# A change to a kernel

A Trainium2 kernel in raw Bass. Each change is traced through the code before it is run; then its result is given, and at the end why.

## The inputs

From the reference program:

~~~python
kernel_name = 'mk_sandwich_d1_jaxref_r8_6a41fa'
~~~

The reference program's inputs, by name, type and shape:

~~~text
L0_attn_x: float32 [16, 256, 128]
L0_attn_w_q: float32 [128, 128]
L0_attn_b_q: float32 [128]
L0_attn_w_k: float32 [128, 128]
L0_attn_b_k: float32 [128]
L0_attn_w_v: float32 [128, 128]
L0_attn_b_v: float32 [128]
L0_attn_w_o: float32 [128, 128]
L0_attn_b_o: float32 [128]
L0_ffn_gate_w: float32 [32, 128]
L0_ffn_e_bias: float32 [32]
L0_ffn_up_w: float32 [32, 64, 128]
L0_ffn_down_w: float32 [32, 128, 64]
L0_ffn_shared_up_w: float32 [256, 128]
L0_ffn_shared_down_w: float32 [128, 256]
~~~

## The kernel

This version passes the check below. Parts that the changes do not touch are left out, as marked.

~~~python
from contextlib import ExitStack
import numpy as np
import concourse.bass as bass
from concourse import mybir
F32 = mybir.dt.float32
BF16 = mybir.dt.bfloat16
F32R = mybir.dt.float32r
I32 = mybir.dt.int32
ALU = mybir.AluOpType
ACT = mybir.ActivationFunctionType
AX = mybir.AxisListType
P = 128
NB, T, D = 16, 256, 128
H, DK = 16, 8
TH = T // P
NT = NB * TH
NBLK = H // 2
UB = NBLK // 2
NU = 2 * NB
SLOTS = 6
Q_PARTS = (0, 0, 0, 1, 1, 2)
K_PARTS = (0, 1, 2, 0, 1, 0)
QK_ROWS = SLOTS * DK
M_ROWS = 3
DIFF_ROWS = 2 * QK_ROWS + 2 * M_ROWS
RING = 4
S1_RING, S2_RING = 3, 2
SCALE = float(DK) ** -0.5
VC = 32
E, EI, GROUPS, TOPG, TOPK = 32, 64, 8, 4, 6
ROUTED_SCALE = 2.5
SI = 256
TILE = 512
NTILE = NB * T // TILE
C4 = TILE // P
RBLK = E * EI // P
FBLK = RBLK + SI // P
HRING = 4
AHEAD = 3
FIRST = TH * AHEAD
ROUTE_AT = ((3, 4, 5, 6, 7, 8, 9, 10, 11, 12, 13, 14),
            (0, 1, 2, 3, 4, 5, 6, 8, 9, 11, 12, 13))
NORM_Y_AT = ((3, 4, 5, 6), (1, 3, 4, 5))
NORM_X1_AT = ((12, 13, 14, 15), (11, 12, 13, 14))
ROUTE_FIRST = (((), (), (), (0,), (), (), (1,), ()),
               ((), (2,), (), (), (3,), (), (), (4,)),
               ((5, 6), (7,), (), (8, 9), (10, 11), (), (), ()))
PREP = (5, 8)
LAG = 3
HIGH_MASK = -(1 << 12)
CUT = TILE // P
NCUT = -(-FBLK // CUT)
CUT_BATCH = 4
EPS = 1e-5
RSQRT_MAGIC = 0x5F3759DF
LN_LINKS = 17
RT_LINKS = 38
class Link:
    def __init__(self, eng, sem, base):
        self.eng, self.sem, self.base, self.n = eng, sem, base, 0
    def __call__(self, instruction):
        self.n += 1
        instruction.then_inc(self.sem, 1)
        self.eng.wait_ge(self.sem, self.base + self.n)
def block_kernel(nc, x, wq, wk, wv, wo, bq, bk, bv, bo, gate, ebias, up, shup, down, shdown,
                 ident_f, ident_b, sel, out):
    with ExitStack() as ctx:
        def sb(name, shape, dt=F32):
            return ctx.enter_context(nc.sbuf_tensor(name, shape, dt))
        def ps(name, shape):
            return ctx.enter_context(nc.psum_tensor(name, shape, F32))
        def sem(name):
            return ctx.enter_context(nc.semaphore(name))
        q_scratch = nc.dram_tensor("q_scratch", (NB, SLOTS, 4, DK, UB, T), BF16).ap()
        k_scratch = nc.dram_tensor("k_scratch", (NB, SLOTS, 4, DK, UB, T), BF16).ap()
# ... lines 76 to 92 left out
        rs4, nm4 = sb("rs4", [P, C4]), sb("nm4", [P, C4])
        nw_v, nw_t, nw_m, nw_d, nw_h = (sb(f"nw_{n}", [P, NT]) for n in "vtmdh")
        work2, work3, work4 = ([sb(f"work{k}_{n}", [P, C4]) for n in "vtmdh"] for k in (2, 3, 4))
        tiny = sb("tiny", [P, 2])
        xn = sb("xn", [P, TH, D])
        xnT = [sb(f"xnT{i}", [P, T]) for i in range(2)]
        q_parts = [sb(f"q_parts{i}", [P, 3, T], BF16) for i in range(2)]
        k_parts = [sb(f"k_parts{i}", [P, 3, T], BF16) for i in range(2)]
        q_rest, k_rest = sb("q_rest", [P, T]), sb("k_rest", [P, T])
        qp = [sb(f"qp{i}", [P, 2, UB, T], BF16) for i in range(RING)]
        kp = [sb(f"kp{i}", [P, UB, T], BF16) for i in range(RING)]
        vv = [sb(f"vv{i}", [P, TH, H, VC]) for i in range(2)]
        mneg = [sb(f"mneg{i}", [P, TH, 2, UB]) for i in range(2)]
        m_rest, m_zero = sb("m_rest", [P, TH, 2, UB]), sb("m_zero", [P, TH, 2, UB])
        m_parts = sb("m_parts", [P, TH, 2, M_ROWS, UB], BF16)
        mT_sb = [sb(f"mT{i}", [2 * M_ROWS * UB, T], BF16) for i in range(2)]
        probs = [sb(f"probs{j}", [P, TH, 2, T]) for j in range(NBLK)]
        oT_sb = sb("oT_sb", [P, 4, T])
        o_rec = sb("o_rec", [P, TH, H])
        o_sb = sb("o_sb", [P, TH, D])
        onT = sb("onT", [P, T])
        yn = sb("yn", [P, C4, D])
        xn2 = sb("xn2", [P, C4, D])
        xT = sb("xT", [P, TILE])
        x_hi, x_lo = ([qp[i][:, part].rearrange("p a b -> p (a b)").bitcast(F32R) for i in range(2)]
                      for part in range(2))
        x_cut = kp[0][:, :, :].rearrange("p a b -> p (a b)").bitcast(F32)
        e_sb = sb("e_sb", [P, C4, E])
        score, choice = sb("score", [P, C4, E]), sb("choice", [P, C4, E])
        pair_hi, pair_lo = sb("pair_hi", [P, C4 * GROUPS, 2]), sb("pair_lo", [P, C4 * GROUPS, 2])
        g_top, g_mid, g_low = (sb(f"g_{n}", [P, C4 * GROUPS]) for n in ("top", "mid", "low"))
        g_score = sb("g_score", [P, C4, GROUPS])
        top8 = sb("top8", [P, C4, 8])
        above, need = sb("above", [P, C4, E]), sb("need", [P, C4])
        tied = [sb(f"tied{i}", [P, C4, E // 2 + E]) for i in range(3)]
        picked_g, picked = sb("picked_g", [P, C4, GROUPS]), sb("picked", [P, C4, E])
        w_sum, comb, c_rest = sb("w_sum", [P, C4]), sb("comb", [P, C4, E]), sb("c_rest", [P, C4, E])
        c_parts = sb("c_parts", [P, C4, 3, E], BF16)
        cT = [sb(f"cT{i}", [3 * E, TILE], BF16) for i in range(2)]
        r_sb = [sb(f"r{i}", [P, TILE]) for i in range(2)]
        r2_sb = [sb(f"rr{i}", [P, TILE]) for i in range(2)]
        h_ring = sb("h_ring", [P, HRING, TILE])
        h_sb = [h_ring[:, i] for i in range(HRING)]
        fT_sb = sb("fT_sb", [P, TILE])
        assert HRING * TILE == RBLK * P and TILE >= SI
        up_in = [h_ring[:, i] for i in range(NCUT - 1)] + [fT_sb[:, 0:SI]]
# ... lines 139 to 141 left out
        pS1 = [ps(f"pS1_{i}", [P, TILE]) for i in range(S1_RING)]
        pS2 = [ps(f"pS2_{i}", [P, 2, T]) for i in range(S2_RING)]
# ... lines 144 to 155 left out
        preset = sem("preset")
        ones_set = sem("ones_set")
# ... lines 158 to 171 left out
        packed = [sem(f"packed{i}") for i in range(RING)]
        v_done = sem("v_done")
        v_kept = sem("v_kept")
        s1_done = sem("s1_done")
# ... lines 176 to 180 left out
        m_packed = [sem(f"m_packed{i}") for i in range(RING)]
        s2_done = sem("s2_done")
# ... lines 183 to 204 left out
        xcut_done = sem("xcut_done")
        xhi_done = sem("xhi_done")
        xlo_done = sem("xlo_done")
# ... lines 208 to 227 left out
        N_WQK, N_WA, N_WB = 5, 5, 10
        N_PARTS = 16 * 6
        Y_ALL = NB
        block = ctx.enter_context(nc.Block())
        def x1_bank(i):
            return pX[:, :] if i < 2 else pF[(i - 1) % 2]
        def part3(eng, wait, b):
            wait(part2_done, b + 1)
            eng.tensor_tensor(q_parts[b % 2][:, 2], q_rest[:, :], q_parts[b % 2][:, 1], ALU.subtract)
            eng.tensor_tensor(k_parts[b % 2][:, 2], k_rest[:, :], k_parts[b % 2][:, 1],
                              ALU.subtract).then_inc(part3_done, 1)
        def norm_chain(eng, wait, link, st, work, rs, nm, before_write=None, fused=False):
            v, t, m, d, half = work
            even, odd = st[:, :, 0:3], st[:, :, 3:6]
# ... lines 242 to 263 left out
        def _(sp):
            xd = x.rearrange("(n p) d -> p n d", p=P)
            sp.dma_start(xbig[:, 0:TH], xd[:, 0:TH]).then_inc(xq_loaded[0], 16)
            sp.dma_start(idf[:, :], ident_f).then_inc(wqk_loaded, 16)
            sp.dma_start(wq_sb[:, :], wq).then_inc(wqk_loaded, 16)
            sp.dma_start(wk_sb[:, :], wk).then_inc(wqk_loaded, 16)
            sp.dma_start(bqk_sb[:, 0:1], bq.unsqueeze(1)).then_inc(wqk_loaded, 16)
            sp.dma_start(bqk_sb[:, 1:2], bk.unsqueeze(1)).then_inc(wqk_loaded, 16)
            sp.dma_start(xbig[:, TH:FIRST], xd[:, TH:FIRST]).then_inc(xq_loaded[1], 16)
            sp.dma_start(wv_sb[:, :], wv).then_inc(wa_loaded, 16)
            sp.dma_start(bv_sb[:, :], bv.unsqueeze(0).to_broadcast((P, D))).then_inc(wa_loaded, 16)
            sp.dma_start(idb[:, :], ident_b).then_inc(wa_loaded, 16)
            sp.dma_start(wo_sb[:, :], wo).then_inc(wa_loaded, 16)
            sp.dma_start(bo_sb[:, :], bo.unsqueeze(0).to_broadcast((P, D))).then_inc(wa_loaded, 16)
            sp.dma_start(xbig[:, FIRST:NT], xd[:, FIRST:NT]).then_inc(xq_loaded[2], 16)
            def write_parts(b):
                sp.wait_ge(part3_done, b + 1)
                for parts, which, scratch in ((q_parts[b % 2], Q_PARTS, q_scratch), (k_parts[b % 2], K_PARTS, k_scratch)):
                    s = 0
                    while s < SLOTS:
                        n = 1
                        step = which[s + 1] - which[s] if s + 1 < SLOTS else 0
                        while s + n < SLOTS and step in (0, 1) and which[s + n] - which[s + n - 1] == step:
                            n += 1
                        dst = scratch[b, s:s + n].rearrange("s u d j t -> (u d j) s t")
                        src = (parts[:, which[s]:which[s] + n, :] if n > 1 and step
                               else parts[:, which[s]:which[s] + 1, :].to_broadcast((P, n, T)))
                        sp.dma_start(dst, src).then_inc(scratch_done[b % 2], 16)
                        s += n
            def load_unit(u):
                b, half = divmod(u, 2)
                sp.wait_ge(scratch_done[b % 2], N_PARTS * (b // 2 + 1))
                if u >= RING:
                    sp.wait_ge(s2_done, TH * UB * (u - RING + 1))
                for hh in range(2):
                    rows = slice(QK_ROWS * hh, QK_ROWS * (hh + 1))
                    for dst, scratch in ((qp[u % RING][rows, hh], q_scratch), (kp[u % RING][rows], k_scratch)):
                        sp.dma_start(dst, scratch[b, :, 2 * half + hh].rearrange("s d j t -> s d (j t)")
                                     ).then_inc(packed[u % RING], 16)
            def load_max(u):
                sp.wait_ge(mT_kept, u + 1)
                for hh in range(2):
                    at, n = 2 * QK_ROWS + M_ROWS * hh, M_ROWS * UB
                    sp.dma_start(qp[u % RING][at:at + M_ROWS, hh], mT_sb[u % 2][n * hh:n * (hh + 1), :]
                                 ).then_inc(m_packed[u % RING], 16)
            write_parts(0)
            sp.wait_ge(preset, 1)
            sp.wait_ge(ones_set, 1)
            load_unit(0)
            load_unit(1)
            write_parts(1)
            load_unit(2)
            load_max(0)
            wb = [(h_ring[:, :, :].rearrange("p a (b c) -> p (a b) c", c=P), up),
                  (fT_sb[:, 0:SI].rearrange("p (b c) -> p b c", c=P), shup),
                  (gate_sb[:, :], gate), (down_sb[:, 0:RBLK], down), (down_sb[:, RBLK:FBLK], shdown), (sel_sb[:, :, :], sel)]
            wb += [(ebias_sb[:, c], ebias.unsqueeze(0).to_broadcast((P, E))) for c in range(C4)]
            assert len(wb) == N_WB
            for b in range(NB):
# ... lines 323 to 330 left out
                if 1 <= b <= 3:
                    for dst, src in wb[4 * (b - 1):4 * b]:
                        sp.dma_start(dst, src).then_inc(wb_loaded, 16)
            od = out.rearrange("(n p) d -> p n d", p=P)
            for i in range(NTILE - 1):
                sp.wait_ge(ot_done, i + 1)
                sp.dma_start(od[:, C4 * i:C4 * (i + 1)], ot[i % 2][:, :, :]).then_inc(stored[i % 2], 16)
            for half in range(2):
                sp.wait_ge(ot_last, half + 1)
                c = C4 // 2 * half
                sp.dma_start(od[:, NT - C4 + c:NT - C4 // 2 + c], ot[(NTILE - 1) % 2][:, c:c + C4 // 2]
                             ).then_inc(stored[(NTILE - 1) % 2], 16)
            sp.wait_ge(stored[0], 16 * (NTILE // 2))
            sp.wait_ge(stored[1], 16 * (NTILE // 2 + 1))
        @block.gpsimd
        def _(pool):
            nc.gpsimd.memset(tiny[:, 0:1], 0.0).then_inc(tiny_set, 1)
            for i in range(RING):
                ins = nc.gpsimd.memset(qp[i][:, :, :, :].rearrange("p a b c -> p (a b c)").bitcast(F32), 0.0)
            ins.then_inc(preset, 1)
            nc.gpsimd.memset(m_zero[:, :, :, :], 0.0)
            for i in range(3):
                nc.gpsimd.memset(tied[i][:, :, :], 0.0)
            for i in range(2):
                nc.gpsimd.memset(vv[i][:, :, :, DK + 1:VC], 0.0)
                ins = nc.gpsimd.memset(vv[i][:, :, :, DK:DK + 1], 1.0)
            ins.then_inc(preset, 1)
            def split_max(u):
                pool.wait_ge(max_done, 2 * UB * (u + 1))
                if u >= 1:
                    pool.wait_ge(mT_done, u)
                link = Link(pool, mparts_link, 3 * u)
                m, zero = mneg[u % 2], m_zero[:, :, :, :]
                link(nc.gpsimd.tensor_tensor(m_parts[:, :, :, 0], m[:, :, :, :], zero, ALU.add))
                link(nc.gpsimd.tensor_tensor(m_rest[:, :, :, :], m[:, :, :, :], m_parts[:, :, :, 0], ALU.subtract))
                link(nc.gpsimd.tensor_tensor(m_parts[:, :, :, 1], m_rest[:, :, :, :], zero, ALU.add))
                nc.gpsimd.tensor_tensor(m_parts[:, :, :, 2], m_rest[:, :, :, :], m_parts[:, :, :, 1],
                                        ALU.subtract).then_inc(mparts_done, 1)
            def norm(i, link_sem, stats_sem, st, work, rs, nm, used, ready):
                link = Link(pool, link_sem, LN_LINKS * i)
                pool.wait_ge(stats_sem, i + 1)
                norm_chain(nc.gpsimd, pool.wait_ge, link, st[:, :, :],
                           [w[:, :] for w in work], rs[:, :], nm[:, :],
                           (used, i) if i >= 1 else None).then_inc(ready, 1)
                assert link.n == LN_LINKS
            def chain_y(i):
                norm(i, ln2_link, y_stats, stats2, work2, rs2, nm2, yn_done, ln2_done)
            def chain_x1(i):
                norm(i, ln3_link, x1_stats, stats3, work3, rs3, nm3, xn2_done, ln3_done)
            def chain_f(i):
                norm(i, ln4_link, f_stats, stats4, work4, rs4, nm4, fn_done, ln4_done)
            def residual1(i):
                pool.wait_ge(yn_done, i + 1)
                xi = xbig[:, C4 * i:C4 * (i + 1)]
                nc.gpsimd.tensor_tensor(xi, xi, yn[:, :, :], ALU.add).then_inc(x1_done, 1)
            def residual2(i):
                pool.wait_ge(fn_done, i + 1)
                if i >= 2:
                    pool.wait_ge(stored[i % 2], 16 * (i // 2))
                nc.gpsimd.tensor_tensor(ot[i % 2][:, :, :], xbig[:, C4 * i:C4 * (i + 1)], fn[:, :, :],
                                        ALU.add).then_inc(ot_done, 1)
            for n, (t0, t1) in enumerate(((TH, FIRST), (FIRST, NT))):
                pool.wait_ge(ln1_stats, n + 1)
                norm_chain(nc.gpsimd, pool.wait_ge, Link(pool, ln1_rest_link, LN_LINKS * n), stats[:, t0:t1],
                           [w[:, t0:t1] for w in (nw_v, nw_t, nw_m, nw_d, nw_h)],
                           rs1[:, t0:t1], nm1[:, t0:t1]).then_inc(ln1_rest_done, 1)
            for u in range(NU):
                split_max(u)
                if u % 2 and u // 2 - 1 + AHEAD < NB:
                    part3(nc.gpsimd, pool.wait_ge, u // 2 - 1 + AHEAD)
                for i in range(2):
                    if u == 2 * PREP[i] + 2:
# ... lines 403 to 419 left out
        def _(act):
            def normalise(out_, in_, rs, nm):
                return nc.scalar.activation(out_, in_, ACT.Identity, bias=nm, scale=rs)
            def copy(out_, in_):
                return nc.scalar.activation(out_, in_, ACT.Copy)
            def norm_x(b):
                act.wait_ge(*((ln1_done, 1) if b == 0 else (ln1_rest_done, 1 if TH * b < FIRST else 2)))
                if b >= 1:
                    act.wait_ge(xnT_done, b)
                for th in range(TH):
                    t = TH * b + th
                    ins = normalise(xn[:, th], xbig[:, t], rs1[:, t:t + 1], nm1[:, t:t + 1])
                ins.then_inc(xn_done, 1)
            def keep_xnT(b):
                act.wait_ge(xnT_done, b + 1)
                if b >= 2:
                    act.wait_ge(v_done, b - 1)
                copy(xnT[b % 2][:, :], pX[:, 0:T]).then_inc(xnT_kept, 1)
            def part1(b):
                act.wait_ge(qk_done, b + 1)
                if b >= 2:
                    act.wait_ge(scratch_done[b % 2], N_PARTS * (b // 2))
                nc.scalar.activation(q_parts[b % 2][:, 0], pX[:, 0:T], ACT.Identity, bias=bqk_sb[:, 0:1])
                nc.scalar.activation(k_parts[b % 2][:, 0], pX[:, T:2 * T], ACT.Identity,
                                     bias=bqk_sb[:, 1:2]).then_inc(part1_done, 1)
            def part2(b):
                act.wait_ge(rest_done, b + 1)
                copy(q_parts[b % 2][:, 1], q_rest[:, :])
                copy(k_parts[b % 2][:, 1], k_rest[:, :]).then_inc(part2_done, 1)
            def keep_mT(u):
                act.wait_ge(mT_done, u + 1)
                if u >= 2:
                    act.wait_ge(m_packed[(u - 2) % RING], 2 * 16 * ((u - 2) // RING + 1))
                copy(mT_sb[u % 2][:, :], pXb[0:2 * M_ROWS * UB, 0:T]).then_inc(mT_kept, 1)
            def exp(b, j):
                if b >= 1:
                    act.wait_ge(pv_done, 4 * (b - 1) + j // 2 + 1)
                for sh in range(TH):
                    n = TH * (NBLK * b + j) + sh
                    act.wait_ge(s2_done, n + 1)
                    nc.scalar.activation(probs[j][:, sh], pS2[n % S2_RING][:, :, :], ACT.Exp,
                                         scale=SCALE).then_inc(exp_done, 1)
            def keep_oT(b, half):
                act.wait_ge(pv_done, 4 * b + 2 * half + 2)
                if b >= 1:
                    act.wait_ge(o_done, TH * b)
                copy(oT_sb[:, 2 * half:2 * half + 2, :], pO[:, :, :]).then_inc(oT_kept, 1)
            def keep_onT(b):
                act.wait_ge(onT_done, b + 1)
                if b >= 1:
                    act.wait_ge(y_done, b)
                copy(onT[:, :], pY[:, 0:T]).then_inc(onT_kept, 1)
            def norm_y(i, c):
                if c == 0:
                    act.wait_ge(ln2_done, i + 1)
                    if i >= 1:
                        act.wait_ge(x1_done, i)
                ins = normalise(yn[:, c], ybig[:, C4 * i + c], rs2[:, c:c + 1], nm2[:, c:c + 1])
                if c == C4 - 1:
                    ins.then_inc(yn_done, 1)
            def norm_x1(i, c):
                if c == 0:
                    act.wait_ge(ln3_done, i + 1)
                    if i >= 1:
                        act.wait_ge(x2T_done, i)
                ins = normalise(xn2[:, c], xbig[:, C4 * i + c], rs3[:, c:c + 1], nm3[:, c:c + 1])
                if c == C4 - 1:
                    ins.then_inc(xn2_done, 1)
            def keep_xT(i):
                act.wait_ge(x2T_done, i + 1)
                if i >= 1:
                    act.wait_ge(logit_done, i)
                    act.wait_ge(xlo_done, i)
                copy(xT[:, :], x1_bank(i)).then_inc(xT_kept, 1)
            def high_x(i):
                act.wait_ge(xcut_done, i + 1)
                if i >= 2:
                    act.wait_ge(up_done, FBLK * (i - 1))
                copy(x_hi[i % 2], x_cut).then_inc(xhi_done, 1)
            def high_up(c):
                act.wait_ge(wcut_done, c + 1)
                blocks = slice(CUT * c, min(CUT * (c + 1), FBLK))
                copy(up_hi[:, blocks].rearrange("p a b -> p (a b)"),
                     w_cut[:, 0:P * (blocks.stop - blocks.start)]).then_inc(whi_done, 1)
            def exp_logits(i):
                act.wait_ge(logit_done, i + 1)
                if i >= 1:
                    act.wait_ge(cparts_done, i)
                nc.scalar.activation(e_sb[:, :, :], pX[:, 0:C4 * E], ACT.Exp, scale=-1.0).then_inc(e_done, 1)
            def keep_cT(i):
                act.wait_ge(cT_done, i + 1)
                if i >= 2:
                    act.wait_ge(spread_done, RBLK * (i - 1))
                copy(cT[i % 2][:, :], pXb[0:3 * E, 0:TILE]).then_inc(cT_kept, 1)
            def relu_square(i, k):
                n = FBLK * i + k
# ... lines 516 to 522 left out
                else:
                    act.wait_ge(down_done, n - HRING + 1)
                    dst = h_sb[n % HRING]
                nc.scalar.activation(dst, r_sb[k % 2][:, :], ACT.Square).then_inc(sq_done, 1)
            def keep_fT(i):
                act.wait_ge(down_done, FBLK * (i + 1))
                if i >= 1:
                    act.wait_ge(f_done, i)
                copy(fT_sb[:, :], pF[i % 2]).then_inc(fT_kept, 1)
            def norm_f(i, c):
                if c == 0:
                    act.wait_ge(ln4_done, i + 1)
                    if i >= 1:
                        act.wait_ge(ot_done, i)
                ins = normalise(fn[:, c], pN[:, D * c:D * (c + 1)], rs4[:, c:c + 1], nm4[:, c:c + 1])
                if i == NTILE - 1:
                    ins.then_inc(fn_last, 1)
                elif c == C4 - 1:
                    ins.then_inc(fn_done, 1)
# ... lines 542 to 626 left out
        def _(dve):
            def rest(b):
                dve.wait_ge(part1_done, b + 1)
                if b >= 1:
                    dve.wait_ge(part3_done, b)
                for i, (left, parts) in enumerate(((q_rest, q_parts[b % 2]), (k_rest, k_parts[b % 2]))):
                    ins = nc.vector.scalar_tensor_tensor(out=left[:, :], in0=pX[:, T * i:T * (i + 1)],
                                                         scalar=bqk_sb[:, i:i + 1], in1=parts[:, 0],
                                                         op0=ALU.add, op1=ALU.subtract)
                ins.then_inc(rest_done, 1)
            def keep_v(b):
                dve.wait_ge(v_done, b + 1)
                if b >= 2:
                    dve.wait_ge(pv_done, 4 * (b - 1))
                nc.vector.tensor_tensor(vv[b % 2][:, :, :, 0:DK],
                                        pY[:, 0:T].rearrange("p (a h d) -> p a h d", a=TH, h=H),
                                        bv_sb[:, :].rearrange("p (h d) -> p h d", h=H).unsqueeze(1)
                                        .to_broadcast((P, TH, H, DK)),
                                        ALU.add).then_inc(v_kept, 1)
            def row_max(u, k):
                if k == 0 and u >= 2:
                    dve.wait_ge(mparts_done, u - 1)
                for hh in range(2):
                    n = 2 * (UB * u + k) + hh
                    dve.wait_ge(s1_done, n + 1)
                    nc.vector.tensor_reduce(mneg[u % 2][:, :, hh, k], pS1[n % S1_RING][:, :].rearrange("p (a s) -> p a s", a=TH),
                                            AX.X, ALU.max, negate=True).then_inc(max_done, 1)
            def norm_o(b, th):
                dve.wait_ge(o_done, TH * b + th + 1)
                o = (pX, pY)[th][:, :].rearrange("p (h c) -> p h c", c=VC)
                nc.vector.reciprocal(o_rec[:, th], o[:, :, DK]).then_inc(rec_done, 1)
                dve.wait_ge(rec_done, TH * b + th + 1)
                if b >= 1:
                    dve.wait_ge(onT_done, b)
                nc.vector.tensor_tensor(o_sb[:, th].rearrange("p (h d) -> p h d", h=H), o[:, :, 0:DK],
                                        o_rec[:, th].unsqueeze(2).to_broadcast((P, H, DK)),
                                        ALU.mult).then_inc(o_kept, 1)
            def keep_y(b):
                dve.wait_ge(y_done, b + 1)
                nc.vector.tensor_tensor(ybig[:, TH * b:TH * (b + 1)],
                                        pY[:, 0:T].rearrange("p (a e) -> p a e", a=TH),
                                        bo_sb[:, :].unsqueeze(1).to_broadcast((P, TH, D)),
                                        ALU.add).then_inc(y_kept, 1)
            def stats_y(i):
                dve.wait_ge(y_kept, 2 * (i + 1))
                if i >= 1:
                    dve.wait_ge(ln2_done, i)
                for c in range(C4):
                    ins = nc.vector.bn_stats(stats2[:, c, :], ybig[:, C4 * i + c])
                ins.then_inc(y_stats, 1)
            def stats_x1(i):
                dve.wait_ge(x1_done, i + 1)
                if i >= 1:
                    dve.wait_ge(ln3_done, i)
                for c in range(C4):
                    ins = nc.vector.bn_stats(stats3[:, c, :], xbig[:, C4 * i + c])
                ins.then_inc(x1_stats, 1)
            def stats_f(i):
                dve.wait_ge(f_done, i + 1)
                if i >= 1:
                    dve.wait_ge(ln4_done, i)
                for c in range(C4):
                    ins = nc.vector.bn_stats(stats4[:, c, :], pN[:, D * c:D * (c + 1)])
                ins.then_inc(f_stats, 1)
            PAD = E // 2
            flat = lambda i, n, s=0: tied[i][:, :, PAD - s:PAD - s + n]
            def pick_ties(link, values, n, at):
                least = top8[:, :, at - 1:at].to_broadcast((P, C4, n))
                nc.vector.tensor_tensor(above[:, :, 0:n], values, least, ALU.is_gt)
                link(nc.vector.tensor_tensor(flat(0, n), values, least, ALU.is_equal))
            def pick_need(link, n, want):
                link(nc.vector.tensor_reduce(need[:, :], above[:, :, 0:n], AX.X, ALU.add))
                link(nc.vector.tensor_scalar(need[:, :], need[:, :], -1.0, float(want), ALU.mult, ALU.add))
            def pick_prefix(link, n, steps):
                for s in steps:
                    src, dst = 0 if s == 0 else 2 - s % 2, 1 + s % 2
                    link(nc.vector.tensor_tensor(flat(dst, n), flat(src, n), flat(src, n, 1 << s), ALU.add))
            def pick_fill(link, n, steps, picked_):
                src = 2 - steps % 2
                link(nc.vector.tensor_tensor(picked_, flat(src, n), need[:, :].unsqueeze(2).to_broadcast((P, C4, n)),
                                             ALU.is_le))
                link(nc.vector.tensor_tensor(picked_, picked_, flat(0, n), ALU.mult))
                link(nc.vector.tensor_tensor(picked_, picked_, above[:, :, 0:n], ALU.add))
            def route(link, i, step):
# ... lines 711 to 756 left out
                if step == 11:
# ... lines 758 to 762 left out
                    link(nc.vector.tensor_copy(c_parts[:, :, 0], comb[:, :, :]))
                    link(nc.vector.tensor_tensor(c_rest[:, :, :], comb[:, :, :], c_parts[:, :, 0], ALU.subtract))
                    link(nc.vector.tensor_copy(c_parts[:, :, 1], c_rest[:, :, :]))
                    nc.vector.tensor_tensor(c_parts[:, :, 2], c_rest[:, :, :], c_parts[:, :, 1],
                                            ALU.subtract).then_inc(cparts_done, 1)
                    assert link.n == RT_LINKS, link.n
            def cut_x(i):
                dve.wait_ge(xT_kept, i + 1)
                if i >= 1:
                    dve.wait_ge(xhi_done, i)
                    dve.wait_ge(xlo_done, i)
                else:
                    dve.wait_ge(s2_done, TH * NBLK * (NB - 1))
                nc.vector.tensor_scalar(x_cut.bitcast(I32), xT[:, :].bitcast(I32), HIGH_MASK, None,
                                        ALU.bitwise_and).then_inc(xcut_done, 1)
                dve.wait_ge(xcut_done, i + 1)
                if i >= 2:
                    dve.wait_ge(up_done, FBLK * (i - 1))
                nc.vector.tensor_tensor(x_lo[i % 2], xT[:, :], x_cut, ALU.subtract).then_inc(xlo_done, 1)
            def cut_up(c):
                if c == 0:
                    dve.wait_ge(wb_loaded, 16 * N_WB)
                else:
                    dve.wait_ge(whi_done, c)
                    dve.wait_ge(wlo_done, c)
                blocks = slice(CUT * c, min(CUT * (c + 1), FBLK))
                bits = w_cut[:, 0:P * (blocks.stop - blocks.start)]
                nc.vector.tensor_scalar(bits.bitcast(I32), up_in[c].bitcast(I32), HIGH_MASK, None,
                                        ALU.bitwise_and).then_inc(wcut_done, 1)
                dve.wait_ge(wcut_done, c + 1)
                nc.vector.tensor_tensor(up_lo[:, blocks].rearrange("p a b -> p (a b)"), up_in[c], bits,
                                        ALU.subtract).then_inc(wlo_done, 1)
            def weigh(i, k):
                n = FBLK * i + k
                dve.wait_ge(sq_done, n + 1)
                dve.wait_ge(spread_done, RBLK * i + k + 1)
                if n >= HRING:
                    dve.wait_ge(down_done, n - HRING + 1)
                if n == 0:
                    dve.wait_ge(wlo_done, NCUT)
                nc.vector.tensor_tensor(h_sb[n % HRING], pC[k % 2], r2_sb[k % 2][:, :],
                                        ALU.mult).then_inc(h_done, 1)
            link = Link(dve, ln1_link, 0)
            for i in range(RING - 1):
                nc.vector.memset(kp[i][2 * QK_ROWS:P, :, :], 1.0)
            dve.wait_ge(xq_loaded[0], 16)
            for t in range(TH):
                ins = nc.vector.bn_stats(stats[:, t, :], xbig[:, t])
            link(ins)
            norm_chain(nc.vector, dve.wait_ge, link, stats[:, 0:TH],
                       [w[:, 0:TH] for w in (nw_v, nw_t, nw_m, nw_d, nw_h)],
                       rs1[:, 0:TH], nm1[:, 0:TH], fused=True).then_inc(ln1_done, 1)
            dve.wait_ge(xq_loaded[1], 16)
            for t in range(TH, FIRST):
                ins = nc.vector.bn_stats(stats[:, t, :], xbig[:, t])
            ins.then_inc(ln1_stats, 1)
            nc.vector.memset(kp[RING - 1][2 * QK_ROWS:P, :, :], 1.0).then_inc(ones_set, 1)
            dve.wait_ge(wqk_loaded, 16 * N_WQK)
            rest(0)
            part3(nc.vector, dve.wait_ge, 0)
            dve.wait_ge(wa_loaded, 16 * N_WA)
            dve.wait_ge(preset, 2)
            keep_v(0)
            dve.wait_ge(xq_loaded[2], 16)
            for t in range(FIRST, FIRST + NT // 3):
                nc.vector.bn_stats(stats[:, t, :], xbig[:, t])
            rest(1)
            part3(nc.vector, dve.wait_ge, 1)
            for t in range(FIRST + NT // 3, NT):
                ins = nc.vector.bn_stats(stats[:, t, :], xbig[:, t])
            ins.then_inc(ln1_stats, 1)
            rest(2)
            for u in range(2):
                for k in range(UB):
                    row_max(u, k)
            rt = Link(dve, rt_link, 0)
# ... lines 839 to 886 left out
            norm_chain(nc.vector, dve.wait_ge, Link(dve, ln4_last, 0), stats4[:, :, :], [w[:, :] for w in work4],
                       rs4[:, :], nm4[:, :], (fn_done, NTILE - 1), fused=True).then_inc(ln4_done, 1)
            for half in range(2):
                dve.wait_ge(fn_last, C4 // 2 * (half + 1))
# ... lines 891 to 896 left out
        def _(pe):
            mm, tr = nc.tensor.matmul, nc.tensor.transpose
            def transpose_x(b):
                pe.wait_ge(xn_done, b + 1)
                for th in range(TH):
                    ins = tr(pX[:, P * th:P * (th + 1)], xn[:, th], idf[:, :])
                ins.then_inc(xnT_done, 1)
            def project_qk(b):
                pe.wait_ge(xnT_kept, b + 1)
                mm(pX[:, 0:T], wq_sb[:, :], xnT[b % 2][:, :], start=True, stop=True)
                mm(pX[:, T:2 * T], wk_sb[:, :], xnT[b % 2][:, :], start=True, stop=True).then_inc(qk_done, 1)
            def project_v(b):
                pe.wait_ge(xnT_kept, b + 1)
                for th in range(TH):
                    ins = mm(pY[:, D * th:D * (th + 1)], xnT[b % 2][:, P * th:P * (th + 1)], wv_sb[:, :],
                             start=True, stop=True)
                ins.then_inc(v_done, 1)
            def scores_by_query(u, k, hh):
                slot, n = u % RING, 2 * (UB * u + k) + hh
                if k == 0 and hh == 0:
                    pe.wait_ge(packed[slot], 4 * 16 * (u // RING + 1))
                if n >= S1_RING:
                    pe.wait_ge(max_done, n - S1_RING + 1)
                for th in range(TH):
                    ins = mm(pS1[n % S1_RING][:, T * th:T * (th + 1)], qp[slot][0:2 * QK_ROWS, hh, k, P * th:P * (th + 1)],
                             kp[slot][0:2 * QK_ROWS, k, :], start=True, stop=True)
                ins.then_inc(s1_done, 1)
            def scores_by_key(b, j, sh):
                u, k = 2 * b + j // UB, j % UB
                slot, n = u % RING, TH * (NBLK * b + j) + sh
                if k == 0 and sh == 0:
                    pe.wait_ge(m_packed[slot], 2 * 16 * (u // RING + 1))
                if n >= S2_RING:
                    pe.wait_ge(exp_done, n - S2_RING + 1)
                mm(pS2[n % S2_RING][:, :, :], kp[slot][0:DIFF_ROWS, k, P * sh:P * (sh + 1)],
                   qp[slot][0:DIFF_ROWS, :, k, :], start=True, stop=True).then_inc(s2_done, 1)
            def outputs(b, g):
                pe.wait_ge(exp_done, TH * (NBLK * b + 2 * g + 2))
                if g == 0:
                    pe.wait_ge(v_kept, b + 1)
                if g % 2 == 0 and 2 * b + g // 2 >= 1:
                    pe.wait_ge(oT_kept, 2 * b + g // 2)
                for sh in range(TH):
                    for h in range(4):
                        ins = mm(pO[VC * h:VC * (h + 1), g % 2], vv[b % 2][:, sh, 4 * g + h, :],
                                 probs[2 * g + h // 2][:, sh, h % 2, :], start=sh == 0, stop=sh == TH - 1)
                ins.then_inc(pv_done, 1)
            def transpose_max(u):
                pe.wait_ge(mparts_done, u + 1)
                for th in range(TH):
                    ins = tr(pXb[0:2 * M_ROWS * UB, P * th:P * (th + 1)],
                             m_parts[:, th].rearrange("p a b c -> p (a b c)"), idb[:, :])
                ins.then_inc(mT_done, 1)
            def transpose_o(b, th):
                pe.wait_ge(oT_kept, 2 * b + 2)
                for g in range(4):
                    ins = tr((pX, pY)[th][:, P * g:P * (g + 1)], oT_sb[:, g, P * th:P * (th + 1)], idf[:, :])
                ins.then_inc(o_done, 1)
            def transpose_on(b):
                pe.wait_ge(o_kept, TH * (b + 1))
                for th in range(TH):
                    ins = tr(pY[:, P * th:P * (th + 1)], o_sb[:, th], idf[:, :])
                ins.then_inc(onT_done, 1)
            def project_y(b):
                pe.wait_ge(onT_kept, b + 1)
                for th in range(TH):
                    ins = mm(pY[:, D * th:D * (th + 1)], onT[:, P * th:P * (th + 1)], wo_sb[:, :],
                             start=True, stop=True)
                ins.then_inc(y_done, 1)
            def transpose_x1(i):
                pe.wait_ge(xn2_done, i + 1)
                for c in range(C4):
                    ins = tr(x1_bank(i)[:, P * c:P * (c + 1)], xn2[:, c], idf[:, :])
                ins.then_inc(x2T_done, 1)
            def logits(i):
                pe.wait_ge(xT_kept, i + 1)
                for c in range(C4):
                    ins = mm(pX[:, E * c:E * (c + 1)], xT[:, P * c:P * (c + 1)], gate_sb[:, :],
                             start=True, stop=True)
                ins.then_inc(logit_done, 1)
            def transpose_c(i):
                pe.wait_ge(cparts_done, i + 1)
                for c in range(C4):
                    ins = tr(pXb[0:3 * E, P * c:P * (c + 1)], c_parts[:, c].rearrange("p a e -> p (a e)"), idb[:, :])
                ins.then_inc(cT_done, 1)
            def up_block(i, k):
# ... lines 983 to 985 left out
                if k == 0:
                    pe.wait_ge(xhi_done, i + 1)
                    pe.wait_ge(xlo_done, i + 1)
                if n == 0:
                    pe.wait_ge(whi_done, NCUT)
                    pe.wait_ge(wlo_done, NCUT)
                mm(pU[k % 2], up_hi[:, k], x_hi[i % 2], start=True, stop=False)
                mm(pU[k % 2], up_hi[:, k], x_lo[i % 2], start=False, stop=False)
                mm(pU[k % 2], up_lo[:, k], x_hi[i % 2], start=False, stop=True).then_inc(up_done, 1)
            def spread_block(i, k):
                if k == 0:
                    pe.wait_ge(cT_kept, i + 1)
                if RBLK * i + k >= 2:
                    pe.wait_ge(h_done, RBLK * i + k - 1)
                mm(pC[k % 2], sel_sb[:, k], cT[i % 2][:, :], start=True, stop=True).then_inc(spread_done, 1)
            def down_block(n):
                i, k = divmod(n, FBLK)
# ... lines 1003 to 1014 left out
            def transpose_f(i):
                pe.wait_ge(fT_kept, i + 1)
                if i >= 1:
                    pe.wait_ge(fn_done, i)
                for c in range(C4):
                    ins = tr(pN[:, P * c:P * (c + 1)], fT_sb[:, P * c:P * (c + 1)], idf[:, :])
                ins.then_inc(f_done, 1)
            pe.wait_ge(wqk_loaded, 16 * N_WQK)
            for b in range(AHEAD):
                if b >= 1:
                    pe.wait_ge(rest_done, b)
                transpose_x(b)
                project_qk(b)
                if b == 0:
                    pe.wait_ge(wa_loaded, 16 * N_WA)
                    project_v(0)
            for u in range(2):
                for k in range(UB):
                    for hh in range(2):
                        scores_by_query(u, k, hh)
                    if u == 1 and k == 1:
                        pe.wait_ge(rest_done, AHEAD)
                        transpose_max(0)
            for b in range(NB):
                proj = b + AHEAD < NB
                last = b == NB - 1
                for j in range(NBLK):
                    for hh in range(2):
                        if not last:
                            scores_by_query(2 * b + 2 + j // UB, j % UB, hh)
                        scores_by_key(b, j, hh)
                        if j == 1 and hh == 0:
                            if b - 1 + AHEAD < NB:
                                pe.wait_ge(rest_done, b + AHEAD)
                            else:
                                pe.wait_ge(mT_kept, 2 * b + 1)
                            transpose_max(2 * b + 1)
                        if j == 6 and hh == 0 and proj:
                            pe.wait_ge(mT_kept, 2 * b + 3)
                            project_qk(b + AHEAD)
# ... lines 1055 to 1065 left out
                    if j == 2 and b >= 1:
                        pe.wait_ge(*((e_done, 1) if b == NB - 3 else (mT_kept, 2 * b + 2)))
                        transpose_o(b - 1, 0)
                    if j == 3:
                        if b >= 1:
                            pe.wait_ge(*((y_kept, b - 1) if last else (v_kept, b + 2)))
                            transpose_o(b - 1, 1)
                        outputs(b, 0)
# ... lines 1074 to 1076 left out
                    if j == 4:
                        pe.wait_ge(*((xT_kept, 1) if b == NB - 4 else
                                     (o_kept, TH * (b - 1) + 1) if b >= 1 else (mT_kept, 2)))
                        if proj:
# ... lines 1081 to 1095 left out
            pe.wait_ge(max_done, H * NB)
            pe.wait_ge(exp_done, TH * NBLK * NB)
            for i in range(NTILE):
                for k in range(FBLK):
# ... lines 1100 to 1121 left out
                    if i + 1 < NTILE:
# ... lines 1123 to 1129 left out
                        if k == 17 - (i >= 1) and i + 2 < NTILE:
                            pe.wait_ge(*((fT_kept, i) if i >= 1 else (y_kept, NB)))
                            transpose_x1(i + 2)
            for n in range(FBLK * NTILE - LAG, FBLK * NTILE):
                down_block(n)
            transpose_f(NTILE - 1)
def kernel(**inputs):
# ... lines 1137 to 1146 left out
        blk, at = divmod(e * EI, P)
# ... lines 1148 to 1170 left out
    for name in names:
        v = np.ascontiguousarray(arrays[name])
        maps[f"in_{name}"] = v
        args.append(nc.dram_tensor(f"in_{name}", v.shape, mybir.dt.from_np(v.dtype), kind="ExternalInput").ap())
    args.append(nc.dram_tensor("out_x", (NB * T, D), F32, kind="ExternalOutput").ap())
# ... lines 1176 to 1179 left out
~~~

## The check

Each version is built for the chip and then run in the instruction-level simulator with its race detector on. The run must end, and the outputs must be finite and agree with the reference within bounds. A version can fail by a data race, a semaphore race, a deadlock, NaN or inf, wrong values, a read of memory that it has not written, or a refusal by the build. The simulator fills memory that was never written with NaN and refuses most reads of bytes that still belong to an earlier tile.

## Change 1, to the kernel above

~~~diff
--- before.py
+++ after.py
@@ -22,10 +22,12 @@
 K_PARTS = (0, 1, 2, 0, 1, 0)
 QK_ROWS = SLOTS * DK
 M_ROWS = 3
-DIFF_ROWS = 2 * QK_ROWS + 2 * M_ROWS
+DIFF_ROWS = QK_ROWS + M_ROWS
+HALF = P // 2
 RING = 4
 S1_RING, S2_RING = 3, 2
 SCALE = float(DK) ** -0.5
+KEY_HEADS = (1, 0)
 VC = 32
 E, EI, GROUPS, TOPG, TOPK = 32, 64, 8, 4, 6
 ROUTED_SCALE = 2.5
@@ -99,14 +101,14 @@
         q_parts = [sb(f"q_parts{i}", [P, 3, T], BF16) for i in range(2)]
         k_parts = [sb(f"k_parts{i}", [P, 3, T], BF16) for i in range(2)]
         q_rest, k_rest = sb("q_rest", [P, T]), sb("k_rest", [P, T])
-        qp = [sb(f"qp{i}", [P, 2, UB, T], BF16) for i in range(RING)]
+        qp = [sb(f"qp{i}", [P, UB, T], BF16) for i in range(RING)]
         kp = [sb(f"kp{i}", [P, UB, T], BF16) for i in range(RING)]
         vv = [sb(f"vv{i}", [P, TH, H, VC]) for i in range(2)]
         mneg = [sb(f"mneg{i}", [P, TH, 2, UB]) for i in range(2)]
         m_rest, m_zero = sb("m_rest", [P, TH, 2, UB]), sb("m_zero", [P, TH, 2, UB])
         m_parts = sb("m_parts", [P, TH, 2, M_ROWS, UB], BF16)
         mT_sb = [sb(f"mT{i}", [2 * M_ROWS * UB, T], BF16) for i in range(2)]
-        probs = [sb(f"probs{j}", [P, TH, 2, T]) for j in range(NBLK)]
+        probs = [sb(f"probs{j}", [P, 2, TH, T]) for j in range(NBLK)]
         oT_sb = sb("oT_sb", [P, 4, T])
         o_rec = sb("o_rec", [P, TH, H])
         o_sb = sb("o_sb", [P, TH, D])
@@ -114,9 +116,9 @@
         yn = sb("yn", [P, C4, D])
         xn2 = sb("xn2", [P, C4, D])
         xT = sb("xT", [P, TILE])
-        x_hi, x_lo = ([qp[i][:, part].rearrange("p a b -> p (a b)").bitcast(F32R) for i in range(2)]
-                      for part in range(2))
-        x_cut = kp[0][:, :, :].rearrange("p a b -> p (a b)").bitcast(F32)
+        x_hi, x_lo = ([ring[i][:, :, :].rearrange("p a b -> p (a b)").bitcast(F32R) for i in range(2)]
+                      for ring in (qp, kp))
+        x_cut = sb("x_cut", [P, TILE])
         e_sb = sb("e_sb", [P, C4, E])
         score, choice = sb("score", [P, C4, E]), sb("choice", [P, C4, E])
         pair_hi, pair_lo = sb("pair_hi", [P, C4 * GROUPS, 2]), sb("pair_lo", [P, C4 * GROUPS, 2])
@@ -296,18 +298,17 @@
                 if u >= RING:
                     sp.wait_ge(s2_done, TH * UB * (u - RING + 1))
                 for hh in range(2):
-                    rows = slice(QK_ROWS * hh, QK_ROWS * (hh + 1))
-                    for dst, scratch in ((qp[u % RING][rows, hh], q_scratch), (kp[u % RING][rows], k_scratch)):
+                    rows = slice(HALF * hh, HALF * hh + QK_ROWS)
+                    for dst, scratch in ((qp[u % RING][rows], q_scratch), (kp[u % RING][rows], k_scratch)):
                         sp.dma_start(dst, scratch[b, :, 2 * half + hh].rearrange("s d j t -> s d (j t)")
                                      ).then_inc(packed[u % RING], 16)
             def load_max(u):
                 sp.wait_ge(mT_kept, u + 1)
                 for hh in range(2):
-                    at, n = 2 * QK_ROWS + M_ROWS * hh, M_ROWS * UB
-                    sp.dma_start(qp[u % RING][at:at + M_ROWS, hh], mT_sb[u % 2][n * hh:n * (hh + 1), :]
+                    at, n = HALF * hh + QK_ROWS, M_ROWS * UB
+                    sp.dma_start(qp[u % RING][at:at + M_ROWS], mT_sb[u % 2][n * hh:n * (hh + 1), :]
                                  ).then_inc(m_packed[u % RING], 16)
             write_parts(0)
-            sp.wait_ge(preset, 1)
             sp.wait_ge(ones_set, 1)
             load_unit(0)
             load_unit(1)
@@ -345,9 +346,6 @@
         @block.gpsimd
         def _(pool):
             nc.gpsimd.memset(tiny[:, 0:1], 0.0).then_inc(tiny_set, 1)
-            for i in range(RING):
-                ins = nc.gpsimd.memset(qp[i][:, :, :, :].rearrange("p a b c -> p (a b c)").bitcast(F32), 0.0)
-            ins.then_inc(preset, 1)
             nc.gpsimd.memset(m_zero[:, :, :, :], 0.0)
             for i in range(3):
                 nc.gpsimd.memset(tied[i][:, :, :], 0.0)
@@ -454,10 +452,10 @@
             def exp(b, j):
                 if b >= 1:
                     act.wait_ge(pv_done, 4 * (b - 1) + j // 2 + 1)
-                for sh in range(TH):
-                    n = TH * (NBLK * b + j) + sh
+                for i, hh in enumerate(KEY_HEADS):
+                    n = 2 * (NBLK * b + j) + i
                     act.wait_ge(s2_done, n + 1)
-                    nc.scalar.activation(probs[j][:, sh], pS2[n % S2_RING][:, :, :], ACT.Exp,
+                    nc.scalar.activation(probs[j][:, hh], pS2[n % S2_RING][:, :, :], ACT.Exp,
                                          scale=SCALE).then_inc(exp_done, 1)
             def keep_oT(b, half):
                 act.wait_ge(pv_done, 4 * b + 2 * half + 2)
@@ -495,7 +493,7 @@
                 act.wait_ge(xcut_done, i + 1)
                 if i >= 2:
                     act.wait_ge(up_done, FBLK * (i - 1))
-                copy(x_hi[i % 2], x_cut).then_inc(xhi_done, 1)
+                copy(x_hi[i % 2], x_cut[:, :]).then_inc(xhi_done, 1)
             def high_up(c):
                 act.wait_ge(wcut_done, c + 1)
                 blocks = slice(CUT * c, min(CUT * (c + 1), FBLK))
@@ -773,12 +771,12 @@
                     dve.wait_ge(xlo_done, i)
                 else:
                     dve.wait_ge(s2_done, TH * NBLK * (NB - 1))
-                nc.vector.tensor_scalar(x_cut.bitcast(I32), xT[:, :].bitcast(I32), HIGH_MASK, None,
+                nc.vector.tensor_scalar(x_cut[:, :].bitcast(I32), xT[:, :].bitcast(I32), HIGH_MASK, None,
                                         ALU.bitwise_and).then_inc(xcut_done, 1)
                 dve.wait_ge(xcut_done, i + 1)
                 if i >= 2:
                     dve.wait_ge(up_done, FBLK * (i - 1))
-                nc.vector.tensor_tensor(x_lo[i % 2], xT[:, :], x_cut, ALU.subtract).then_inc(xlo_done, 1)
+                nc.vector.tensor_tensor(x_lo[i % 2], xT[:, :], x_cut[:, :], ALU.subtract).then_inc(xlo_done, 1)
             def cut_up(c):
                 if c == 0:
                     dve.wait_ge(wb_loaded, 16 * N_WB)
@@ -804,7 +802,8 @@
                                         ALU.mult).then_inc(h_done, 1)
             link = Link(dve, ln1_link, 0)
             for i in range(RING - 1):
-                nc.vector.memset(kp[i][2 * QK_ROWS:P, :, :], 1.0)
+                for hh in range(2):
+                    nc.vector.memset(kp[i][HALF * hh + HALF // 2:HALF * (hh + 1), :, :], 1.0)
             dve.wait_ge(xq_loaded[0], 16)
             for t in range(TH):
                 ins = nc.vector.bn_stats(stats[:, t, :], xbig[:, t])
@@ -816,12 +815,14 @@
             for t in range(TH, FIRST):
                 ins = nc.vector.bn_stats(stats[:, t, :], xbig[:, t])
             ins.then_inc(ln1_stats, 1)
-            nc.vector.memset(kp[RING - 1][2 * QK_ROWS:P, :, :], 1.0).then_inc(ones_set, 1)
+            for hh in range(2):
+                ins = nc.vector.memset(kp[RING - 1][HALF * hh + HALF // 2:HALF * (hh + 1), :, :], 1.0)
+            ins.then_inc(ones_set, 1)
             dve.wait_ge(wqk_loaded, 16 * N_WQK)
             rest(0)
             part3(nc.vector, dve.wait_ge, 0)
             dve.wait_ge(wa_loaded, 16 * N_WA)
-            dve.wait_ge(preset, 2)
+            dve.wait_ge(preset, 1)
             keep_v(0)
             dve.wait_ge(xq_loaded[2], 16)
             for t in range(FIRST, FIRST + NT // 3):
@@ -911,25 +912,48 @@
                     ins = mm(pY[:, D * th:D * (th + 1)], xnT[b % 2][:, P * th:P * (th + 1)], wv_sb[:, :],
                              start=True, stop=True)
                 ins.then_inc(v_done, 1)
-            def scores_by_query(u, k, hh):
+            def query_scores(u, k, hh, th):
                 slot, n = u % RING, 2 * (UB * u + k) + hh
+                rows = slice(HALF * hh, HALF * hh + QK_ROWS)
+                return mm(pS1[n % S1_RING][:, T * th:T * (th + 1)], qp[slot][rows, k, P * th:P * (th + 1)],
+                          kp[slot][rows, k, :], start=True, stop=True)
+            def key_scores(u, k, i, sh):
+                slot, n = u % RING, 2 * (UB * u + k) + i
+                rows = slice(HALF * KEY_HEADS[i], HALF * KEY_HEADS[i] + DIFF_ROWS)
+                return mm(pS2[n % S2_RING][:, sh], kp[slot][rows, k, P * sh:P * (sh + 1)], qp[slot][rows, k, :],
+                          start=True, stop=True)
+            def query_scores_free(u, k, hh):
+                n = 2 * (UB * u + k) + hh
                 if k == 0 and hh == 0:
-                    pe.wait_ge(packed[slot], 4 * 16 * (u // RING + 1))
+                    pe.wait_ge(packed[u % RING], 4 * 16 * (u // RING + 1))
                 if n >= S1_RING:
                     pe.wait_ge(max_done, n - S1_RING + 1)
-                for th in range(TH):
-                    ins = mm(pS1[n % S1_RING][:, T * th:T * (th + 1)], qp[slot][0:2 * QK_ROWS, hh, k, P * th:P * (th + 1)],
-                             kp[slot][0:2 * QK_ROWS, k, :], start=True, stop=True)
-                ins.then_inc(s1_done, 1)
-            def scores_by_key(b, j, sh):
-                u, k = 2 * b + j // UB, j % UB
-                slot, n = u % RING, TH * (NBLK * b + j) + sh
-                if k == 0 and sh == 0:
-                    pe.wait_ge(m_packed[slot], 2 * 16 * (u // RING + 1))
+            def key_scores_free(u, k, i):
+                n = 2 * (UB * u + k) + i
+                if k == 0 and i == 0:
+                    pe.wait_ge(m_packed[u % RING], 2 * 16 * (u // RING + 1))
                 if n >= S2_RING:
                     pe.wait_ge(exp_done, n - S2_RING + 1)
-                mm(pS2[n % S2_RING][:, :, :], kp[slot][0:DIFF_ROWS, k, P * sh:P * (sh + 1)],
-                   qp[slot][0:DIFF_ROWS, :, k, :], start=True, stop=True).then_inc(s2_done, 1)
+            def scores_by_query(u, k):
+                for hh in range(2):
+                    query_scores_free(u, k, hh)
+                for th in range(TH):
+                    for hh in range(2):
+                        ins = query_scores(u, k, hh, th)
+                        if th == TH - 1:
+                            ins.then_inc(s1_done, 1)
+            def scores_by_key(u, k, i):
+                key_scores_free(u, k, i)
+                for sh in range(TH):
+                    ins = key_scores(u, k, i, sh)
+                ins.then_inc(s2_done, 1)
+            def scores_by_both(uq, uk, k, i):
+                query_scores_free(uq, k, i)
+                key_scores_free(uk, k, i)
+                query_scores(uq, k, i, 0)
+                key_scores(uk, k, i, 0)
+                query_scores(uq, k, i, 1).then_inc(s1_done, 1)
+                key_scores(uk, k, i, 1).then_inc(s2_done, 1)
             def outputs(b, g):
                 pe.wait_ge(exp_done, TH * (NBLK * b + 2 * g + 2))
                 if g == 0:
@@ -939,7 +963,7 @@
                 for sh in range(TH):
                     for h in range(4):
                         ins = mm(pO[VC * h:VC * (h + 1), g % 2], vv[b % 2][:, sh, 4 * g + h, :],
-                                 probs[2 * g + h // 2][:, sh, h % 2, :], start=sh == 0, stop=sh == TH - 1)
+                                 probs[2 * g + h // 2][:, h % 2, sh, :], start=sh == 0, stop=sh == TH - 1)
                 ins.then_inc(pv_done, 1)
             def transpose_max(u):
                 pe.wait_ge(mparts_done, u + 1)
@@ -1030,8 +1054,7 @@
                     project_v(0)
             for u in range(2):
                 for k in range(UB):
-                    for hh in range(2):
-                        scores_by_query(u, k, hh)
+                    scores_by_query(u, k)
                     if u == 1 and k == 1:
                         pe.wait_ge(rest_done, AHEAD)
                         transpose_max(0)
@@ -1041,8 +1064,9 @@
                 for j in range(NBLK):
                     for hh in range(2):
                         if not last:
-                            scores_by_query(2 * b + 2 + j // UB, j % UB, hh)
-                        scores_by_key(b, j, hh)
+                            scores_by_both(2 * b + 2 + j // UB, 2 * b + j // UB, j % UB, hh)
+                        else:
+                            scores_by_key(2 * b + j // UB, j % UB, hh)
                         if j == 1 and hh == 0:
                             if b - 1 + AHEAD < NB:
                                 pe.wait_ge(rest_done, b + AHEAD)
~~~

### Trace

1. Hunks in order.
- Constants: `DIFF_ROWS` goes from 102 to 51; `HALF` = 64 and `KEY_HEADS` = (1, 0) are added.
- Buffers: `qp` loses its head axis and becomes [P, 4, 256] bf16. `probs` axes go from (sh, head, T) to (head, sh, T).
- `x_hi` lies in qp[0..1], `x_lo` in kp[0..1], and `x_cut` is its own [P, 512] F32 tensor.
- `load_unit`, `load_max`: destination rows are 64·hh onwards. The SP wait on `preset` goes.
- Pool: the qp memsets and their `preset` increment go.
- ACT: `exp` walks heads, not key halves. `high_x` reads the new `x_cut`.
- DVE: `cut_x` uses the new `x_cut`; the ones memsets move to rows 32:64 and 96:128; the `preset` wait drops to 1.
- PE: score helpers are rewritten, a merged `scores_by_both` appears, and `outputs` indexes `probs` differently. The callers change.

2. Space. Each qp shrinks from 4096 to 2048 bytes per partition, 8192 in all; x_cut adds 2048. Use of SBUF falls.

3. Which rows do the query matmuls read, and who writes them? `rows = slice(HALF * hh, HALF * hh + QK_ROWS)` is 0:48 or 64:112. `load_unit` fills exactly those rows of qp and kp, with destination [48, 4, 256] and source [6, 8, 1024], as many elements in the same order. `packed` gains 4·16 per unit, and `query_scores_free` waits for 64·(u//4+1): 64 for units 0 to 3, 128 for unit 4, 512 for unit 31. Rows match on both operands.

4. Key matmuls read 0:51 or 64:115. qp rows 48:51 and 112:115 come from `load_max`: `at` = 48 or 112, three partitions of 4·256 from twelve rows of mT, laid out (head, part, k). Partition `at`+part therefore receives k = 0..3, which is what `[rows, k, :]` selects. `m_packed` gains 32 per unit and the wait asks 32·(u//4+1). Without the qp memset, rows 51:64 and 115:128 stay unwritten in the attention phase, but no slice reaches them: 0+51 and 64+51 are the ends.

5. Are kp rows 48:51 and 112:115 ones? The DVE memsets cover 32:64 and 96:128. The DMA then overwrites 32:48 and 96:112 and never touches 48:64. The memset must precede the DMA because they now overlap. SP keeps `sp.wait_ge(ones_set, 1)` before `load_unit(0)`, and the increment sits on the last of the eight memsets. The Trainium skill's TensorE page calls ACT and DVE strict FIFO queues, so the seven earlier ones lie ahead of it. Starts at 32 and 96 with 32 partitions each stay inside a quadrant.

6. Does removing the first `preset` increment strand a waiter? The remaining increment comes after vv, m_zero and tied memsets. DVE's `dve.wait_ge(preset, 1)` thus means what 2 meant. SP's wait covered only the qp memset, and the first writer of qp is now the DMA. m_zero is read on Pool after `max_done`, which DVE raises after its preset wait, so that chain survives.

7. Arithmetic. Formerly zeros suppressed the other head; now the contraction contains only one head. Unit 0, k 0, i 0: `KEY_HEADS[0]` = 1, rows 64:115, bank pS2[0], both sh halves. `exp(0, 0)` has i=0, hh=1, n=0, reads pS2[0] and writes `probs[0][:, 1]`. At i=1: rows 0:51, bank pS2[1], `probs[0][:, 0]`. Shapes agree: [P, 2, 256] on both sides. `outputs` reads `probs[2g + h//2][:, h % 2, sh, :]`, head then key half. Correct pairing.

8. Counts. `s2_done` still gains two per k, eight per unit, 256 overall. PE's n = 2(4u+k)+i with u = 2b+j//4 equals exp's 2(8b+j)+i: for b=7, j=5, i=1 both give 123. `exp_done` for `outputs(0,0)` is 4, covering j 0 and 1 with both heads. The final b=15, j=7, i=1 gives n=255 and the 256th increment.

9. Different row tiles in one PSUM bank? The skill's PSUM page says concurrent TensorE writes from different row tiles into one bank × quadrant collide. In `scores_by_query`, rows 0 and rows 64 alternate, with banks n%3 and (n+1)%3: 0 and 1, then 2 and 0. Bank 0 at n=3 changes row tile, but `max_done` ≥ 1 is awaited first, hence n=0's matmuls are complete and read. For n=15, `max_done` ≥ 13 guards bank 0. In `scores_by_both`, query half i and key half 1−i are opposite, in pS1 and pS2. The following step swaps halves but writes other banks: pS2 parity is tied to one row tile forever, and pS1 advances by one. Two th halves of a bank share a row tile.

10. Flags: `start=True, stop=True` on each half of a bank clears bits only; nothing accumulates, so the earlier half's data stays. pS1 increments: the hh=0 final matmul precedes the hh=1 one, and the skill's TensorE page states that MATMULs start and end in pc order even when tiled. Therefore `s1_done` ≥ n+1 names the correct bank for `row_max`.

11. Can the merged waits deadlock? Before, the query was issued ahead of the key's wait; now it sits behind `exp_done` ≥ n−1. exp n−2 needs key n−2, issued two steps before. At b=0, j=0, i=0, `m_packed[0]` needs `transpose_max(0)`, issued in the prologue at u=1, k=1, from unit 0 maxima only. At j=4 `m_packed` for unit 2b+1 needs `transpose_max(2b+1)`, issued at j=1, from maxima of the previous b. A cycle would need ACT work ahead of exp n−2 to depend on the current query's maximum. The ACT and DVE interleavings are left out, so no such edge can be shown. In the prologue, both query waits at k need `max_done` n−1 at most, meaning maxima of scores already issued.

12. Slot reuse. `load_unit(4)` waits `s2_done` ≥ 8, all of unit 0's keys; unit 0's queries precede those on PE. Unit 31 waits 8·28 = 224, the end of unit 27. `load_max(u)` follows `load_unit(u)`'s wait. Closed for qp and kp alike.

13. Is kp free when `x_lo` lands there? `cut_x(0)` waits `s2_done` ≥ 2·8·15 = 240, all of units 0..29. Slots 0 and 1 were last held by 28 and 29; b=15 uses units 30 and 31, slots 2 and 3. So qp[0..1] and kp[0..1] are dead. ACT's `high_x` follows `xcut_done`, itself after that wait. Each buffer is 2048 bytes, 512 F32R elements. For i ≥ 2 both writers wait `up_done` ≥ FBLK·(i−1), the last reader of i−2.

14. x_cut is written by DVE before either reader (`xcut_done`), and rewritten only after `xhi_done` ≥ i and `xlo_done` ≥ i. Every `x_cut` operand is an SBUF F32 slice, legal for both engines; the I32 bitcast keeps the width.

15. Operand legality: matmul operands both start at partition 0 or 64, K = 48 or 51 fits within 64 rows, output is [128, 256] F32 in half a bank.

16. `probs` guard: `exp` still waits `pv_done` 4(b−1)+j//2+1 before either head is written, covering both new head slices.

17. Weighing: the riskiest new access is the interleaved row-tile writing of pS1 and pS2; it closes on distinct banks plus `pe.wait_ge(max_done, n - S1_RING + 1)`. Next is `x_lo` over kp, closed by the 240 wait. What stays open is only the unseen ACT/DVE order around the merged wait. The forecast is that the version passes.

Verdict before the run: it passes the check (chance of passing: 87 in 100).

### Result

The version passed the check. It also gave the right result on a Trainium2 chip.

## Why change 1 passed

A near version failed with a data race:

~~~text
RaceCondition: Single-core race (core 0)
WRITE(qp2) without proper synchronization with prior op READ(qp2) which is PE instruction #1800, but this WRITE is only synchronized with PE instructions through #1790.
Prior Instruction I-9113 :  PE Matmult out=[dt.float32@pS2_0_set+256:[[512, 128], [1, 256]]] in=[dt.bfloat16@qp2_set+65536:[[1024, 51], [1, 256]], dt.bfloat16@kp2_set+65664:[[1024, 51], [1, 128]]] start_tensor_calc=True stop_tensor_calc=True tile_size=(64, 128) tile_position=(64, 0)  update:S[s2_done]++1
[cut]
~~~

From that version to this one:

~~~diff
--- before.py
+++ after.py
@@ -119,5 +119,5 @@
         x_hi, x_lo = ([ring[i][:, :, :].rearrange("p a b -> p (a b)").bitcast(F32R) for i in range(2)]
                       for ring in (qp, kp))
-        x_cut = qp[2][:, :, :].rearrange("p a b -> p (a b)").bitcast(F32)
+        x_cut = sb("x_cut", [P, TILE])
         e_sb = sb("e_sb", [P, C4, E])
         score, choice = sb("score", [P, C4, E]), sb("choice", [P, C4, E])
@@ -494,5 +494,5 @@
                 if i >= 2:
                     act.wait_ge(up_done, FBLK * (i - 1))
-                copy(x_hi[i % 2], x_cut).then_inc(xhi_done, 1)
+                copy(x_hi[i % 2], x_cut[:, :]).then_inc(xhi_done, 1)
             def high_up(c):
                 act.wait_ge(wcut_done, c + 1)
@@ -772,10 +772,10 @@
                 else:
                     dve.wait_ge(s2_done, TH * NBLK * (NB - 1))
-                nc.vector.tensor_scalar(x_cut.bitcast(I32), xT[:, :].bitcast(I32), HIGH_MASK, None,
+                nc.vector.tensor_scalar(x_cut[:, :].bitcast(I32), xT[:, :].bitcast(I32), HIGH_MASK, None,
                                         ALU.bitwise_and).then_inc(xcut_done, 1)
                 dve.wait_ge(xcut_done, i + 1)
                 if i >= 2:
                     dve.wait_ge(up_done, FBLK * (i - 1))
-                nc.vector.tensor_tensor(x_lo[i % 2], xT[:, :], x_cut, ALU.subtract).then_inc(xlo_done, 1)
+                nc.vector.tensor_tensor(x_lo[i % 2], xT[:, :], x_cut[:, :], ALU.subtract).then_inc(xlo_done, 1)
             def cut_up(c):
                 if c == 0:
~~~

The easiest thing to break is the home of `x_cut`. `cut_x(0)` waits only for `s2_done` ≥ TH·NBLK·(NB−1) = 240, which covers the key matmuls of units 0 to 29. Units 30 and 31 are still read in the last pass, from slots 2 and 3. Only slots 0 and 1 are dead, and this change gives both to `x_hi` (qp) and `x_lo` (kp). The old home kp[0] is thus taken, and `x_cut = sb("x_cut", [P, TILE])` supplies separate bytes.

The near version put `x_cut` over qp[2]. Its message names a qp2 read at partition 64, k = 0, with output to the second half of pS2_0 and an increment of `s2_done`. That shape fits unit 30 with i = 0, sh = 1, whose increment is the 241st, one past the wait. The message does not name the writing instruction; likely it is the `tensor_scalar` in `cut_x(0)`.

The deciding rule comes from the code and the message: a buffer laid over a ring slot needs a wait that covers that slot's last reader. The 240 wait does so for slots 0 and 1, not for 2. The near version on a chip: not run.

The trace in hindsight. The forecast was right. Step 13 decided it: the 240 wait covers units 0 to 29, and "b=15 uses units 30 and 31, slots 2 and 3". Step 14 adds the ordering of `x_cut` itself. Step 17 ranks the row-tile writes as riskiest, while the near run points at the placement of `x_cut`. Step 11 rested on left-out ACT and DVE interleavings; the run that ended shows no deadlock in the simulator, and the chip run gave the right result. Step 12 leaned on SP order that is partly left out.

To carry over. When a change lays scratch over ring slots, work out which units the last pass still reads and check that each slot reused was last held by a unit that the writer's wait already covers.
